# A change to a kernel

A Trainium2 kernel in Tile for eight cores. Each change is traced through the code before it is run; then its result is given, and at the end why.

## The inputs

From the reference program:

~~~python
kernel_name = 'mk_vit_tower_cls_d1_tok_img512_r4_086c2f'
~~~

The reference program's inputs, by name, type and shape, before any split over the cores:

~~~text
x: bfloat16 [64, 2, 104, 104]
cls_tok: bfloat16 [1, 1, 128]
L0_tok_gamma: bfloat16 [10, 104, 104]
L0_tok_beta: bfloat16 [10, 104, 104]
L0_tok_W: bfloat16 [128, 10, 8, 8]
L0_tok_b: bfloat16 [128]
L0_attn_Wq: bfloat16 [128, 128]
L0_attn_Wk: bfloat16 [128, 128]
L0_attn_Wv: bfloat16 [128, 128]
L0_attn_memory0: bfloat16 [128, 128]
L0_ffn_W: bfloat16 [7, 160, 160]
L0_ffn_b: bfloat16 [7, 160]
~~~

## The kernel

This version passes the check below.

~~~python
from concourse import mybir
import concourse.bass as bass
import concourse.tile as tile
import numpy as np
import ml_dtypes
from concourse.replica_groups import logical_to_physical_core_id, CoreAddress, get_dma_mask_from_physical
BF = mybir.dt.bfloat16
F32 = mybir.dt.float32
AL = mybir.AluOpType
AF = mybir.ActivationFunctionType
G = [list(range(8))]
AX = mybir.AxisListType.X
CH = [(0, 4), (4, 7), (7, 11), (11, 13)]
HALF = [(0, 7), (7, 13)]
PIECES = [(0, 7), (7, 13)]
GO = [0, 3, 4, 1, 2]
NPIX = 10.0 * 104 * 104
def input_shard_spec():
    return {}
def _consts():
    bf = ml_dtypes.bfloat16
    ca = np.zeros((128, 288), dtype=bf)
    for p in range(128):
        ca[p, p] = 1
    for s in range(2):
        for b in range(64):
            ca[64 * s + b, 128 + 2 * b + s] = 1
    for g in range(5):
        for c in range(2):
            for s in range(2):
                ca[g * 4 + c * 2 + s, 256 + c * 10 + g * 2 + s] = 1
    cb = np.zeros((128, 976), dtype=bf)
    for q in range(4):
        for k in range(2):
            for s in range(2):
                cb[q * 4 + k * 2 + s, (2 * q + s) * 64:(2 * q + s) * 64 + 64] = 1
    for p in range(128):
        cb[p, 512 + p % 64] = 1
        cb[p, 512 + 64 + p % 64] = 1
    cen = np.eye(128) - 1.0 / 128
    cb[:, 640:768] = cen.astype(bf)
    for b in range(64):
        cb[b, 768 + b] = 1
    cb[:, 832] = 1.0 / 128
    for q in range(4):
        for s in range(2):
            cb[:, 836 + q * 4 + s] = -1
            cb[:, 852 + q * 4 + 2 + s] = 1
    for q in range(16):
        for sx in range(2):
            cb[0, 896 + q * 4 + 2 + sx] = 1
    for c in range(2):
        for i in range(8):
            for j in range(8):
                px = c * 64 + i * 8 + j
                h = 0 if i < 4 else 1
                cb[px, 960 + h] = 1
                if j < 4:
                    cb[px, 960 + 4 + 2 + h] = 1
                else:
                    cb[px, 960 + 8 + 2 + h] = 1
    ct = np.zeros((8, 128, 144), dtype=bf)
    gm = np.ones((8, 128, 5, 13, 2), dtype=bf)
    for r in range(8):
        sr = min(2 * r, 11)
        for s in range(2):
            row = sr + s
            ok = (r <= 5) or (r == 6 and s == 1)
            for half in range(2):
                w = 1.0 if (row == 0 and half == 0) or (row == 12 and half == 1) else 2.0
                ct[r, 64 * s:64 * s + 64, half] = (1 + 2 * w) if ok else 0
                ct[r, 64 * s:64 * s + 64, 2 + half] = -w if ok else 0
            ct[r, 64 * s:64 * s + 64, 4] = 0.0 if ok else 1e30
            for c in range(2):
                for i in range(8):
                    for j in range(8):
                        px = c * 64 + i * 8 + j
                        for g in range(1, 5):
                            down = g >= 3
                            right = g in (2, 4)
                            if down and row == 0 and i < 4:
                                gm[r, px, g, :, s] = 0
                            if (not down) and row == 12 and i >= 4:
                                gm[r, px, g, :, s] = 0
                            if (not right) and j < 4:
                                gm[r, px, g, 0, s] = 0
                            if right and j >= 4:
                                gm[r, px, g, 12, s] = 0
    ct[:, :, 6:136] = gm.reshape(8, 128, 130)
    for r in range(8):
        ct[r, :, 136:136 + r] = 1
    return ca, cb, ct
def kernel(tc, ins, outs):
    nc = tc.nc
    out = outs[0]
    V, S, P, T = nc.vector, nc.scalar, nc.gpsimd, nc.tensor
    ET = mybir.EngineType
    ca_np, cb_np, ct_np = _consts()
    cad = nc.inline_tensor(ca_np, name="cad")
    cbd = nc.inline_tensor(cb_np, name="cbd")
    ctd = nc.inline_tensor(ct_np, name="ctd")
    with tc.sbuf_pool(name="sbuf", bufs=1) as pool, tc.psum_pool(name="pa", bufs=3) as ppa, tc.psum_pool(name="pb", bufs=3) as ppb, tc.psum_pool(name="pm", bufs=2) as pm:
        def sb(shape, dt, name):
            return pool.tile(shape, dt, name=name)
        def A(shape, dt, name):
            return ppa.tile(shape, dt, name=name, tag="a")
        def B(shape, dt, name):
            return ppb.tile(shape, dt, name=name, tag="b")
        def M(shape, dt, name):
            return pm.tile(shape, dt, name=name, tag="m")
        x = ins["x"][:, :, :, :].rearrange("b c i j -> b c (i j)")
        gb_in = [ins[n][:, :, :].rearrange("g i j -> g (i j)") for n in ("L0_tok_gamma", "L0_tok_beta")]
        xs = [sb([128, 8 + 1664 + 8], BF, f"xs{c}") for c in range(2)]
        xm = [t[:, 8:8 + 1664] for t in xs]
        wz = sb([128, 512], BF, "wz")
        gmr = [sb([20, 832], BF, f"gmr{k}") for k in range(2)]
        ca = sb([128, 288], BF, "ca")
        cb = sb([128, 976], BF, "cb")
        ct = sb([128, 144], BF, "ct")
        mi = sb([128, 7, 128], BF, "mi")
        W = sb([128, 640], BF, "W")
        W3 = sb([128, 4, 128], BF, "W3")
        brow = sb([1, 128], BF, "brow")
        ccol = sb([128, 1], BF, "ccol")
        crow = sb([64, 128], BF, "crow")
        wsq = sb([1, 2], F32, "wsq")
        sta = sb([128, 8, 2], F32, "sta")
        Sall = sb([128, 8, 128], BF, "Sall")
        oa = sb([128, 8, 13, 128], BF, "oa")
        o = sb([128, 13, 128], BF, "o")
        GX = {ET.PE, ET.Activation, ET.DVE, ET.Pool, ET.SP}
        def img(c, off, n):
            v = x[:, c, 0:n]
            return bass.AP(v.tensor, v.offset + off, [list(v.ap[0]), [1, n]])
        ncol = len(PIECES)
        with tc.collective(replica_groups=G, shared_outs=[sta[:], Sall[:], oa[:]], sems=2 + 2 * ncol) as cc, tc.manual_schedule(engines=GX):
            sems = cc.sems
            V.memset(xs[0][0:64, 0:424], 0.0)
            V.memset(xs[0][64:128, 0:8], 0.0)
            V.memset(xs[1][64:128, 1256:1680], 0.0)
            V.memset(xs[1][0:64, 1672:1680], 0.0)
            V.memset(xs[1][:, 0:8], 0.0)
            V.memset(xs[0][:, 1672:1680], 0.0)
            V.memset(wz[:], 0.0)
            for arm in tc.SwitchCoreId([ET.SP, ET.Activation], n=128):
                r = arm.logical % 8
                r0 = min(2 * r, 11) * 832
                D = nc.sync.dma_start
                D(out=xm[0][64:128], in_=img(0, r0 + 416, 1664))
                S.dma_start(out=gmr[0][:], in_=gb_in[0][:, r0:r0 + 1664].rearrange("g (s f) -> g s f", s=2))
                if r == 0:
                    D(out=xm[0][0:64, 416:1664], in_=img(0, r0, 1248))
                else:
                    D(out=xm[0][0:64], in_=img(0, r0 - 416, 1664))
                D(out=xm[1][0:64], in_=img(1, r0 - 416, 1664))
                n1 = 1248 if r >= 6 else 1664
                D(out=xm[1][64:128, 0:n1], in_=img(1, r0 + 416, n1))
                D(out=ct[:], in_=ctd[r])
                D(out=W[:], in_=ins["L0_tok_W"][:, :, :, :].rearrange("e c i j -> e (c i j)"))
                D(out=gmr[1][:], in_=gb_in[1][:, r0:r0 + 1664].rearrange("g (s f) -> g s f", s=2))
            P.dma_start(out=ca[:], in_=cad[:])
            nc.sync.dma_start(out=cb[:], in_=cbd[:])
            for i, n in enumerate(["L0_attn_Wq", "L0_attn_Wk", "L0_attn_Wv", "L0_attn_memory0"]):
                nc.sync.dma_start(out=W3[:, (0, 1, 3, 2)[i]], in_=ins[n][:, :])
            P.dma_start(out=crow[:], in_=ins["cls_tok"][0, :, :].broadcast_to([64, 128]))
            gt = sb([128, 5, 16, 2, 2], BF, "gt")
            V.memset(wsq[:], 1.0)
            eps7 = sb([128, 1], F32, "eps7")
            V.memset(eps7[:], 1e-7)
            V.memset(gt[:], 0.0)
            dum = M([128, 512], F32, "dum")
            def warm(n):
                for k in range(n):
                    T.matmul(dum[:], wz[:, 0:128], wz[:], start=True, stop=True)
            warm(7)
            S.activation(wsq[:, 1:2], wsq[:, 0:1], AF.Sqrt)
            ident = ca[:, 0:128]
            perm = ca[:, 128:256]
            selc = [ca[0:20, 256:266], ca[0:20, 266:276]]
            mk = cb[0:16, 0:512].rearrange("p (q b) -> p q b", b=64)
            cen = cb[:, 640:768]
            d64 = cb[:, 768:832]
            o128 = cb[:, 832:833]
            selk = [cb[:, 836:852], cb[:, 852:868]]
            krow = cb[0:1, 896:960]
            wcol = cb[:, 960:972].rearrange("p (k f) -> p k f", k=3)
            pf = sb([128, 8], F32, "pf")
            cf = sb([128, 128], F32, "cf")
            xp = sb([128, 13, 128], BF, "xp")
            xq = [sb([128, 14, 128], BF, f"xq{a}") for a in range(2)]
            def relay(eng, dst, w0, w1, row0, col0, c):
                n = w1 - w0
                base = 8 + row0 * 104 + col0 + 8 * w0
                src = xs[c][:, base:base + 7 * 104 + 8 * n]
                src = bass.AP(src.tensor, src.offset, [list(src.ap[0]), [8, n], [104, 8], [1, 8]])
                d = dst[:, w0:w1, 64 * c:64 * c + 64].rearrange("p w (i j) -> p w i j", i=8)
                (S.copy if eng is S else eng.tensor_copy)(d, src)
            gmx = [sb([20, 13, 64], BF, f"gmx{k}") for k in range(2)]
            def grelay(eng, k):
                eng.tensor_copy(gmx[k][:].rearrange("p w (i j) -> p w i j", j=8), gmr[k][:].rearrange("p (i w j) -> p w i j", i=8, w=13))
            gps = []
            def gtrans(k):
                g = M([128, 13, 10], F32, f"gps{k}")
                for j in range(13):
                    for c in range(2):
                        T.matmul(g[64 * c:64 * c + 64, j], gmx[k][:, j], selc[c], start=True, stop=True)
                gps.append(g)
            gtm = sb([128, 5, 13, 2], BF, "gtm")
            def gview(k):
                return gps[k][:].rearrange("p j (g s) -> p g j s", s=2)
            st = sb([128, 2, 6], F32, "st")
            sqx = sb([128, 2, 128], BF, "sqx")
            (a0, b0), (a1, b1) = HALF
            grelay(P, 0)
            gtrans(0)
            warm(4)
            cls = sb([128, 64], BF, "cls")
            cst = sb([64, 8], F32, "cst")
            cj = sb([64, 128], F32, "cj")
            accs = sb([128, 2, 4], F32, "accs")
            junk = sb([128, 416], BF, "junk")
            for c in range(2):
                relay(V, xp, a0, b0, 4, 0, c)
                relay(V, xq[0], a0, b0 + 1, 0, -4, c)
                relay(V, xq[1], a0, b0 + 1, 8, -4, c)
                if c == 0:
                    relay(V, xp, a1, b1, 4, 0, c)
                    relay(P, xq[0], a1 + 1, b1 + 1, 0, -4, c)
                    relay(P, xq[1], a1 + 1, b1 + 1, 8, -4, c)
                    P.dma_start(out=brow[:], in_=ins["L0_tok_b"][:].unsqueeze(0))
                else:
                    relay(P, xp, a1, b1, 4, 0, c)
                    relay(P, xq[0], a1 + 1, b1 + 1, 0, -4, c)
                    relay(P, xq[1], a1 + 1, b1 + 1, 8, -4, c)
                for h in range(2):
                    v = xs[c][:, 8 + 416 + 416 * h:8 + 832 + 416 * h]
                    S.activation(junk[:], v, AF.Copy, accum_out=accs[:, 0, 2 * c + h:2 * c + h + 1])
                    S.activation(junk[:], v, AF.Square, accum_out=accs[:, 1, 2 * c + h:2 * c + h + 1])
                if c == 0:
                    S.copy(gt[:, :, 0:13, 0, :], gview(0))
            V.tensor_tensor(gtm[:], gview(0), ct[:, 6:136].rearrange("p (g j s) -> p g j s", g=5, s=2), AL.mult)
            S.activation(sqx[:, 0:2], xp[:, 0:13:12], AF.Square)
            grelay(P, 1)
            P.dma_start(out=ccol[:], in_=ins["cls_tok"][0, :, :].rearrange("o e -> e o"), allow_slow_non_contiguous=True)
            gx = sb([128, 5, 13, 64, 2], BF, "gx")
            def trans(h, al, which, d):
                a, b = HALF[h]
                n = b - a
                if which == 0:
                    d[0] = al([128, n, 64, 2], BF, f"pe{h}")
                    for k in range(n):
                        T.matmul(d[0][:, k], xp[:, a + k], perm, is_transpose=True)
                else:
                    q = which - 1
                    d[which] = al([128, n + 1, 64, 2], BF, f"p{q}{h}")
                    for k in range(n + 1):
                        T.matmul(d[which][:, k], xq[q][:, a + k], perm, is_transpose=True)
            def srcs(h, d):
                n = HALF[h][1] - HALF[h][0]
                return [d[0][:, 0:n], d[2][:, 0:n], d[2][:, 1:n + 1], d[1][:, 0:n], d[1][:, 1:n + 1]]
            def gam(h, srcs, g):
                a, b = HALF[h]
                V.tensor_tensor(gx[:, g, a:b], srcs[g], gtm[:, g, a:b].unsqueeze(2).broadcast_to([128, b - a, 64, 2]), AL.mult)
            SS = sb([128, 2, 2, 128], BF, "SS")
            cv = [None] * 4
            def conv(c, al, gs):
                a, b = CH[c]
                if cv[c] is None:
                    cv[c] = al([128, b - a, 128], F32, f"cv{c}")
                for g in gs:
                    T.matmul(cv[c][:].rearrange("p j t -> p (j t)"), WT[:, g], gx[:, g, a:b].rearrange("p j b s -> p j s b"), start=(g == GO[0]), stop=False)
            d0, d1 = {}, {}
            WT = sb([128, 5, 128], BF, "WT")
            WX = sb([128, 2, 128], BF, "WX")
            MP = sb([128, 2, 128], BF, "MP")
            McT, P0cT = MP[:, 0], MP[:, 1]
            WvT = sb([128, 128], BF, "WvT")
            Y = sb([128, 2, 128], BF, "Y")
            Y2 = sb([128, 128], BF, "Y2")
            GT = sb([128, 64], BF, "GT")
            GB = sb([16, 4, 128], BF, "GB")
            vcl = sb([1, 128], BF, "vcl")
            ucl = sb([128, 64], BF, "ucl")
            scl = sb([128, 128], BF, "scl")
            ocl = sb([64, 128], BF, "ocl")
            h2c = sb([64, 128], F32, "h2c")
            ch = sb([64, 4], F32, "ch")
            cjk = sb([64, 128], F32, "cjk")
            tot = sb([128, 2], F32, "tot")
            ms = sb([128, 10], F32, "ms")
            dg = sb([128, 2, 64], BF, "dg")
            srow = sb([16, 64], BF, "srow")
            St = sb([16, 8, 64], BF, "St")
            for q in range(3):
                trans(0, A, q, d0)
            s0 = srcs(0, d0)
            wps = M([128, 5, 128], BF, "wps")
            for g in range(5):
                T.matmul(wps[:, g], W[:, 128 * g:128 * g + 128], ident, is_transpose=True)
            for q in range(3):
                trans(1, B, q, d1)
            s1 = srcs(1, d1)
            gtrans(1)
            tx = M([128, 2, 2, 128], F32, "tx")
            for q in range(2):
                T.matmul(tx[:, 0, q], xp[:, 12 * q], ident, start=True, stop=True)
            for q in range(2):
                T.matmul(tx[:, 1, q], sqx[:, q], ident, start=True, stop=True)
            S.copy(WT[:], wps[:])
            S.copy(gt[:, :, 0:13, 1, :], gview(1))
            S.copy(SS[:], tx[:])
            tps = M([128, 2, 128], BF, "tps")
            T.matmul(tps[:, 0], W3[:, 2], ident, is_transpose=True)
            T.matmul(tps[:, 1], W3[:, 3], ident, is_transpose=True)
            S.copy(WX[:], tps[:])
            sf = M([128, 2, 4], F32, "sf")
            for k in range(2):
                for q in range(2):
                    T.matmul(sf[:, k], SS[:, k, q], wcol[:, q + 1], start=(q == 0), stop=(q == 1))
            for g in GO:
                gam(0, s0, g)
            V.tensor_copy(pf[:], ct[:, 0:8])
            V.tensor_tensor(st[:, :, 0:4].rearrange("p k (c h) -> p k c h", c=2), accs[:].rearrange("p k (c h) -> p k c h", c=2), pf[:, 0:2].unsqueeze(1).unsqueeze(1).broadcast_to([128, 2, 2, 2]), AL.mult)
            V.tensor_tensor(st[:, :, 4:6], sf[:, :, 2:4], pf[:, 2:4].unsqueeze(1).broadcast_to([128, 2, 2]), AL.mult)
            sp = sb([128, 2], F32, "sp")
            V.tensor_reduce(sp[:], st[:], AX, AL.add)
            cc.remote_dma_broadcast_einops(sta[:], sp[:], remote_sem=sems[0], repeat="R p f -> S p R f")
            gam(1, s1, GO[0])
            gam(1, s1, GO[1])
            S.activation(cj[:], crow[:], AF.Copy, scale=1.0 / 128, accum_out=cst[:, 2:3])
            S.activation(cj[:], crow[:], AF.Square, accum_out=cst[:, 1:2])
            P.tensor_scalar(cf[:], cb[:, 512:640], 1.0 / NPIX, None, AL.mult)
            P.tensor_tensor(cst[:, 4:5], cst[:, 2:3], cst[:, 2:3], AL.mult)
            P.tensor_scalar(cst[:, 3:4], cst[:, 1:2], 1.0 / 128, 1e-5, AL.mult, AL.add)
            P.tensor_tensor(cst[:, 5:6], cst[:, 3:4], cst[:, 4:5], AL.subtract)
            P.tensor_copy(cls[:], ccol[:].broadcast_to([128, 64]))
            P.tensor_tensor(mi[:], ident.unsqueeze(1).broadcast_to([128, 7, 128]), ct[:, 136:143].unsqueeze(2).broadcast_to([128, 7, 128]), AL.mult)
            GTp = M([128, 64], F32, "GTp")
            for g in range(5):
                T.matmul(GTp[:], WT[:, g], gt[:, g].rearrange("p j k s -> p (j k s)"), start=(g == 0), stop=False)
            T.matmul(GTp[:], brow[:], krow, start=False, stop=True)
            S.copy(GT[:], GTp[:])
            conv(0, A, GO)
            mps = M([128, 2, 128], F32, "mps")
            T.matmul(mps[:, 0], W3[:, 0], W3[:, 1], start=True, stop=True)
            T.matmul(mps[:, 1], W3[:, 0], WX[:, 0], start=True, stop=True)
            S.copy(Y[:], mps[:])
            GBp = M([16, 4, 128], BF, "GBp")
            for c, (a, b) in enumerate(CH):
                T.matmul(GBp[:, c], GT[:, 4 * a:4 * a + 16], ident, is_transpose=True)
            S.copy(GB[:], GBp[:])
            conv(1, A, GO)
            mp2 = M([128, 3, 128], F32, "mp2")
            T.matmul(mp2[:, 0], Y[:, 0], cen, start=True, stop=True)
            T.matmul(mp2[:, 1], cen, Y[:, 1], start=True, stop=True)
            T.matmul(mp2[:, 2], cen, WX[:, 1], start=True, stop=True)
            S.copy(Y2[:], mp2[:, 0])
            S.copy(P0cT, mp2[:, 1])
            S.activation(WvT[:], mp2[:, 2], AF.Copy, scale=0.01)
            cc.wait_inc(sems[0], 16, acquire=[sta[:]])
            gam(1, s1, GO[2])
            V.tensor_reduce(tot[:], sta[:].rearrange("p r k -> p k r"), AX, AL.add)
            sps = M([128, 512], F32, "sps")
            T.matmul(sps[:, 0:2], cf[:], tot[:], start=True, stop=True)
            S.activation(ms[:, 8:9], sps[:, 0:1], AF.Square)
            S.activation(ms[:, 2:3], sps[:, 1:2], AF.Identity, bias=eps7[:])
            S.copy(ms[:, 0:1], sps[:, 0:1])
            S.activation(ms[:, 1:2], ms[:, 8:9], AF.Sqrt, bias=ms[:, 2:3], scale=-1.0)
            conv(2, A, GO[0:2])
            conv(3, B, GO[0:2])
            gam(1, s1, GO[3])
            V.tensor_scalar(dg[:, 0], d64, ms[:, 0:1], None, AL.mult)
            V.tensor_scalar(dg[:, 1], d64, ms[:, 1:2], None, AL.mult)
            mp3 = M([128, 128], F32, "mp3")
            T.matmul(mp3[:], Y2[:], cen, start=True, stop=True)
            S.copy(McT, mp3[:])
            for k in range(2):
                T.matmul(sps[0:16, 64:128], selk[k], dg[:, k], start=(k == 0), stop=(k == 1))
            S.copy(srow[:], sps[0:16, 64:128])
            conv(2, A, GO[2:4])
            conv(3, B, GO[2:4])
            gam(1, s1, GO[4])
            V.tensor_tensor(St[:], mk, srow[:].unsqueeze(1).broadcast_to([16, 8, 64]), AL.mult)
            V.tensor_tensor(ms[:, 3:4], ms[:, 1:2], ms[:, 1:2], AL.mult)
            V.reciprocal(cst[:, 5:6], cst[:, 5:6])
            V.scalar_tensor_tensor(ms[:, 5:6], ms[:, 3:4], 1e-5, pf[:, 4:5], AL.mult, AL.add)
            V.reciprocal(ms[:, 7:8], ms[:, 3:4])
            epc = ms[:, 5:6]
            P.tensor_scalar(cst[:, 6:7], cst[:, 5:6], 64.0, None, AL.mult)
            conv(2, A, GO[4:5])
            conv(3, B, GO[4:5])
            T.matmul(sps[0:1, 128:256], ccol[:], WvT[:], start=True, stop=True)
            T.matmul(sps[:, 256:320], McT, cls[:], start=True, stop=True)
            hX = sb([128, 13, 128], BF, "hX")
            Ux = sb([128, 13, 128], BF, "Ux")
            sq = sb([128, 13, 128], BF, "sq")
            ht = sb([128, 13, 128], BF, "ht")
            hz = sb([128, 13, 128], BF, "hz")
            vv = sb([128, 13, 128], BF, "vv")
            t1 = sb([128, 13], F32, "t1")
            t2 = sb([128, 13], F32, "t2")
            e2 = sb([128, 13], F32, "e2")
            vs = sb([128, 13], F32, "vs")
            rsd = sb([128, 13], F32, "rsd")
            zd = sb([128, 13], F32, "zd")
            Fb = sb([128, 3, 2, 128], BF, "Fb")
            St_b = sb([128, 128], BF, "St_b")
            T0b = sb([128, 128], BF, "T0b")
            def corr(c):
                n = CH[c][1] - CH[c][0]
                T.matmul(cv[c][:].rearrange("p j t -> p (j t)"), GB[:, c], St[:, 0:2 * n], start=False, stop=True)
            corr(0)
            corr(1)
            corr(2)
            corr(3)
            stp = B([128, 2, 13], F32, "stp")
            vp = [None] * 4
            tp = [None] * 2
            def tok(c):
                a, b = CH[c]
                for j in range(a, b):
                    T.matmul(tp[c // 2][:, j - CH[c // 2 * 2][0]], hX[:, j], ident, is_transpose=True)
                for j in range(a, b):
                    T.matmul(vp[c][:, j - a], hX[:, j], WvT[:], start=True, stop=True)
            def stats(c):
                a, b = CH[c]
                for j in range(a, b):
                    T.matmul(stp[:, 0, j:j + 1], hX[:, j], o128, start=True, stop=True)
                for j in range(a, b):
                    T.matmul(stp[:, 1, j:j + 1], sq[:, j], o128, start=True, stop=True)
            def chain(a, b):
                V.tensor_copy(t1[:, a:b], stp[:, 0, a:b])
                V.tensor_tensor(t1[:, a:b], t1[:, a:b], t1[:, a:b], AL.mult)
                V.scalar_tensor_tensor(t2[:, a:b], stp[:, 1, a:b], epc, t1[:, a:b], AL.add, AL.subtract)
                V.reciprocal(vs[:, a:b], t2[:, a:b])
            def vsc(c):
                a, b = CH[c]
                V.tensor_tensor(vv[:, a:b], vp[c][:], vs[:, a:b].unsqueeze(2).broadcast_to([128, b - a, 128]), AL.mult)
            def hte(eng, c):
                a, b = CH[c]
                q0 = CH[c // 2 * 2][0]
                (S.copy if eng is S else V.tensor_copy)(ht[:, a:b], tp[c // 2][:, a - q0:b - q0])
            def facc(c):
                a, b = CH[c]
                for j in range(a, b):
                    for s in range(2):
                        T.matmul(Fp[s][:], ht[64 * s:64 * s + 64, j], vv[64 * s:64 * s + 64, j], start=(j == 0), stop=(j == b - 1), skip_group_check=True)
            def uproj(c, al):
                a, b = CH[c]
                up = al([128, b - a, 128], F32, f"up{c}")
                T.matmul(up[:].rearrange("p j t -> p (j t)"), McT, hX[:, a:b].rearrange("p j t -> p (j t)"), start=True, stop=True)
                return up
            def hxe(eng, c):
                a, b = CH[c]
                (S.copy if eng is S else V.tensor_copy)(hX[:, a:b], cv[c][:])
            def sqe(eng, c):
                a, b = CH[c]
                if eng is S:
                    S.activation(sq[:, a:b], cv[c][:], AF.Square)
                else:
                    eng.tensor_tensor(sq[:, a:b], hX[:, a:b], hX[:, a:b], AL.mult)
            hxe(S, 0)
            hxe(V, 2)
            sqe(S, 0)
            tp[0] = A([128, 7, 128], BF, "tpA")
            vp[0] = A([128, 4, 128], F32, "vp0")
            hxe(S, 1)
            sqe(S, 1)
            tok(0)
            stats(0)
            hxe(V, 3)
            sqe(V, 2)
            sqe(V, 3)
            vp[1] = A([128, 3, 128], F32, "vp1")
            tok(1)
            stats(1)
            hte(S, 0)
            hte(S, 1)
            chain(0, 7)
            tp[1] = B([128, 6, 128], BF, "tpB")
            vp[2] = B([128, 4, 128], F32, "vp2")
            tok(2)
            stats(2)
            vsc(0)
            hte(S, 2)
            S.activation(vcl[:], sps[0:1, 128:256], AF.Copy, scale=cst[0:1, 6:7])
            S.copy(ucl[:], sps[:, 256:320])
            S.activation(cst[:, 7:8], cst[:, 5:6], AF.Sqrt)
            T.matmul(sps[:, 384:512], crow[0:1], vcl[:], start=True, stop=True)
            S.copy(scl[:], sps[:, 384:512])
            Fp = [M([128, 128], F32, f"Fp{s}") for s in range(2)]
            vp[3] = A([128, 2, 128], F32, "vp3")
            tok(3)
            stats(3)
            facc(0)
            vsc(1)
            chain(7, 13)
            hte(S, 3)
            S.copy(Fb[:, 0, 0], Fp[0][:])
            S.copy(Fb[:, 0, 1], Fp[1][:])
            facc(1)
            vsc(2)
            S.copy(Fb[:, 1, 0], Fp[0][:])
            S.copy(Fb[:, 1, 1], Fp[1][:])
            up0 = uproj(0, A)
            up1 = uproj(1, A)
            vsc(3)
            facc(2)
            S.copy(Fb[:, 2, 0], Fp[0][:])
            S.copy(Fb[:, 2, 1], Fp[1][:])
            facc(3)
            S.copy(T0b[:], Fp[0][:])
            V.tensor_tensor(St_b[:], Fp[1][:], T0b[:], AL.add)
            cc.remote_dma_broadcast_einops(Sall[:], St_b[:], remote_sem=sems[1], repeat="R p f -> S p R f")
            S.copy(Ux[:, 0:4], up0[:])
            V.tensor_copy(Ux[:, 4:7], up1[:])
            up2 = uproj(2, B)
            up3 = uproj(3, B)
            S.copy(Ux[:, 7:11], up2[:])
            V.tensor_copy(Ux[:, 11:13], up3[:])
            S.activation(rsd[:], vs[:], AF.Sqrt)
            S.activation(zd[:], t2[:], AF.Sqrt, scale=ms[:, 7:8])
            for j in range(9, 13):
                P.tensor_scalar(hz[:, j], ht[:, j], zd[:, j:j + 1], None, AL.mult)
            V.tensor_tensor(hz[:, 0:9], ht[:, 0:9], zd[:, 0:9].unsqueeze(2).broadcast_to([128, 9, 128]), AL.mult)
            pos = [None] * 4
            offm = {}
            scal = [A, A, A]
            def scores(c, grp, eng):
                a, b = CH[c]
                n = b - a
                ncols = sum(n - jj for jj in grp) * 64
                scp = A([128, ncols], F32, f"scp{c}_{grp[0]}")
                scs = sb([128, ncols], BF, f"scs{c}_{grp[0]}")
                off = 0
                for jj in grp:
                    w = (n - jj) * 64
                    for s in range(2):
                        T.matmul(scp[64 * s:64 * s + 64, off:off + w], hX[:, a + jj, 64 * s:64 * s + 64], Ux[:, a + jj:b, 64 * s:64 * s + 64], start=True, stop=True)
                    for q in range(jj, n):
                        offm[(c, jj, q)] = (scs, off + 64 * (q - jj))
                    off += w
                (S.copy if eng is S else V.tensor_copy)(scs[:], scp[:])
            def base_(c, al):
                a, b = CH[c]
                n = b - a
                po = al([128, n, 128], F32, f"po{c}")
                pos[c] = po
                for j in range(n):
                    T.matmul(po[:, j], hX[:, a + j], P0cT, start=(j == 0), stop=False)
            def fbase(c):
                a, b = CH[c]
                for j in range(b - a):
                    for s in range(2):
                        T.matmul(pos[c][64 * s:64 * s + 64, j], Ux[:, a + j, 64 * s:64 * s + 64], Fb[:, c - 1, s], start=False, stop=False)
            def apply_(c):
                a, b = CH[c]
                for j in range(b - a):
                    for jj in range(j + 1):
                        scs, off = offm[(c, jj, j)]
                        for s in range(2):
                            T.matmul(pos[c][64 * s:64 * s + 64, j], scs[64 * s:64 * s + 64, off:off + 64], vv[64 * s:64 * s + 64, a + jj], start=False, stop=False)
            def resid(c):
                a, b = CH[c]
                T.matmul(pos[c][:].rearrange("p j t -> p (j t)"), ident, hz[:, a:b].rearrange("p j t -> p (j t)"), start=False, stop=False)
            scores(0, [0, 1], S)
            scores(0, [2, 3], V)
            scores(1, [0, 1, 2], S)
            base_(0, B)
            base_(1, B)
            base_(2, B)
            fbase(1)
            fbase(2)
            scores(2, [0, 1], V)
            scores(2, [2, 3], S)
            scores(3, [0, 1], V)
            apply_(0)
            apply_(1)
            pxp = M([128, 128], F32, "pxp")
            T.matmul(pxp[:], ident, scl[:], start=True, stop=False)
            cc.wait_inc(sems[1], 16, acquire=[Sall[:]])
            for k in range(7):
                T.matmul(pxp[:], mi[:, k], Sall[:, k], start=False, stop=(k == 6))
            Pb = sb([128, 2, 128], BF, "Pb")
            S.copy(Pb[:, 0], pxp[:])
            V.tensor_tensor(Pb[:, 1], pxp[:], T0b[:], AL.add)
            V.tensor_scalar(e2[:], t2[:], 1.28e-3, None, AL.mult)
            bn = sb([128, 13, 6], F32, "bn")
            f = sb([128, 8, 13], F32, "f")
            def pfin(c):
                a, b = CH[c]
                for j in range(b - a):
                    for s in range(2):
                        T.matmul(pos[c][64 * s:64 * s + 64, j], Ux[:, a + j, 64 * s:64 * s + 64], Pb[:, s], start=False, stop=(j == b - a - 1))
            def bstat(c):
                a, b = CH[c]
                for j in range(b - a):
                    V.bn_stats(bn[:, a + j], pos[c][:, j])
            sm = sb([128, 13, 2], F32, "sm")
            def small(a, b):
                q = slice(a, b)
                V.tensor_tensor(sm[:, q], bn[:, q, 1:3], bn[:, q, 4:6], AL.add)
                V.tensor_tensor(f[:, 1, q], bn[:, q, 1], bn[:, q, 4], AL.subtract)
                V.tensor_tensor(f[:, 3, q], sm[:, q, 1], e2[:, q], AL.add)
                V.scalar_tensor_tensor(f[:, 1, q], f[:, 1, q], 32.0, f[:, 1, q], AL.mult, AL.mult)
                V.tensor_tensor(f[:, 3, q], f[:, 3, q], f[:, 1, q], AL.add)
                V.reciprocal(f[:, 3, q], f[:, 3, q])
                S.activation(f[:, 4, q], f[:, 3, q], AF.Sqrt, scale=128.0)
            def small2(a, b):
                q = slice(a, b)
                V.scalar_tensor_tensor(f[:, 5, q], sm[:, q, 0], -0.5, f[:, 4, q], AL.mult, AL.mult)
                V.tensor_tensor(f[:, 4, q], f[:, 4, q], rsd[:, q], AL.add)
            def fin(c, engs):
                a, b = CH[c]
                for j in range(b - a):
                    A_, B_ = f[:, 4, a + j:a + j + 1], f[:, 5, a + j:a + j + 1]
                    if engs[j] is S:
                        S.activation(o[:, a + j], pos[c][:, j], AF.Identity, bias=B_, scale=A_)
                    else:
                        V.tensor_scalar(o[:, a + j], pos[c][:, j], A_, B_, AL.mult, AL.add)
            resid(0)
            pfin(0)
            resid(1)
            pfin(1)
            bstat(0)
            small(0, 4)
            bstat(1)
            small2(0, 4)
            fin(0, [S, S, S, V])
            small(4, 7)
            base_(3, A)
            fbase(3)
            apply_(2)
            apply_(3)
            resid(2)
            pfin(2)
            resid(3)
            pfin(3)
            bstat(2)
            small2(4, 7)
            fin(1, [S, S, V])
            bstat(3)
            small(7, 13)
            small2(7, 13)
            fin(2, [S, V, S, V])
            fin(3, [S, V])
            cp2 = M([64, 128], F32, "cp2")
            T.matmul(cp2[:], cls[:], P0cT, start=True, stop=False)
            T.matmul(cp2[:], ucl[:], scl[:], start=False, stop=True)
            V.scalar_tensor_tensor(h2c[:], cp2[:], cst[:, 7:8], crow[:], AL.mult, AL.add, accum_out=ch[:, 0:1])
            S.activation(cjk[:], h2c[:], AF.Square, accum_out=ch[:, 1:2])
            V.tensor_scalar(ch[:, 0:2], ch[:, 0:2], 1.0 / 128, None, AL.mult)
            V.tensor_tensor(ch[:, 2:3], ch[:, 0:1], ch[:, 0:1], AL.mult)
            V.scalar_tensor_tensor(ch[:, 1:2], ch[:, 1:2], 1e-5, ch[:, 2:3], AL.add, AL.subtract)
            V.reciprocal(ch[:, 1:2], ch[:, 1:2])
            S.activation(ch[:, 2:3], ch[:, 1:2], AF.Sqrt)
            V.scalar_tensor_tensor(ch[:, 3:4], ch[:, 0:1], -1.0, ch[:, 2:3], AL.mult, AL.mult)
            V.tensor_scalar(ch[:, 2:3], ch[:, 2:3], 1.0, None, AL.add)
            V.tensor_scalar(ocl[:], h2c[:], ch[:, 2:3], ch[:, 3:4], AL.mult, AL.add)
            outv = out[:, :, :]
            for arm in tc.SwitchCoreId([ET.Pool, ET.SP], n=128):
                me = arm.logical % 8
                base = arm.logical - me
                tgt = logical_to_physical_core_id(base, 0)
                if me == 0:
                    cc.wait_entry_barrier(synchronizes=[oa[:]])
                    def store(eng, src, r, a, b):
                        if r == 6:
                            eng.dma_start(out=outv[:, 157 + a:157 + b, :], in_=src[64:128, a:b])
                            return
                        t0 = 1 + 26 * r
                        dst = outv[:, t0:t0 + 26, :].rearrange("b (s t) e -> s b t e", s=2)[:, :, a:b, :].rearrange("s b t e -> s b (t e)")
                        eng.dma_start(out=dst, in_=src[:, a:b].rearrange("p t e -> p (t e)"))
                    for k, (a, b) in enumerate(PIECES):
                        store(nc.sync, o, 0, a, b)
                        for far in range(2):
                            rs = [1, 2, 3] if not far else [4, 5, 6]
                            tot_inc = 0
                            for r in rs:
                                m = get_dma_mask_from_physical(logical_to_physical_core_id(base + r, 0), tgt)
                                tot_inc += bin(m).count("1")
                            cc.wait_inc(sems[2 + 2 * k + far], tot_inc, acquire=[oa[:, rs[0]:rs[-1] + 1, a:b]])
                            for r in rs:
                                store(nc.sync if r % 2 else P, oa[:, r], r, a, b)
                    nc.sync.dma_start(out=outv[:, 0, :], in_=ocl[:])
                elif me <= 6:
                    far = 1 if me >= 4 else 0
                    myp = logical_to_physical_core_id(arm.logical, 0)
                    pa = CoreAddress.from_physical(tgt)
                    mask = get_dma_mask_from_physical(myp, tgt)
                    for k, (a, b) in enumerate(PIECES):
                        cc.remote_dma(oa[:, me, a:b], o[:, a:b], remote_sem=sems[2 + 2 * k + far], pid=pa.pnc, routing_id=pa.rid, dma_engine_mask=mask)
~~~

## The check

Each version is built for the chip and then run in the instruction-level simulator with its race detector on. The run must end, and the outputs must be finite and agree with the reference within bounds. A version can fail by a data race, a semaphore race, a deadlock, NaN or inf, wrong values, a read of memory that it has not written, or a refusal by the build. The simulator fills memory that was never written with NaN and refuses most reads of bytes that still belong to an earlier tile. Tile gives a tile its slot at its first write; tiles of one tag take their slots in the order in which the code first writes them, while other ready work may be reordered; a deadlock over slots is found when the kernel is built.

## Change 1, to the kernel above

~~~diff
--- before.py
+++ after.py
@@ -200,14 +200,15 @@
                 eng.tensor_copy(gmx[k][:].rearrange("p w (i j) -> p w i j", j=8), gmr[k][:].rearrange("p (i w j) -> p w i j", i=8, w=13))
             gps = []
             def gtrans(k):
-                g = M([128, 13, 10], F32, f"gps{k}")
+                gf = M([128, 160], F32, f"gps{k}")
+                g = gf[:, 0:130].rearrange("p (j k) -> p j k", k=10)
                 for j in range(13):
                     for c in range(2):
                         T.matmul(g[64 * c:64 * c + 64, j], gmx[k][:, j], selc[c], start=True, stop=True)
-                gps.append(g)
+                gps.append((g, gf))
             gtm = sb([128, 5, 13, 2], BF, "gtm")
             def gview(k):
-                return gps[k][:].rearrange("p j (g s) -> p g j s", s=2)
+                return gps[k][0].rearrange("p j (g s) -> p g j s", s=2)
             st = sb([128, 2, 6], F32, "st")
             sqx = sb([128, 2, 128], BF, "sqx")
             (a0, b0), (a1, b1) = HALF
@@ -219,6 +220,7 @@
             cj = sb([64, 128], F32, "cj")
             accs = sb([128, 2, 4], F32, "accs")
             junk = sb([128, 416], BF, "junk")
+            junkv = sb([128, 416], BF, "junkv")
             for c in range(2):
                 relay(V, xp, a0, b0, 4, 0, c)
                 relay(V, xq[0], a0, b0 + 1, 0, -4, c)
@@ -232,14 +234,17 @@
                     relay(P, xp, a1, b1, 4, 0, c)
                     relay(P, xq[0], a1 + 1, b1 + 1, 0, -4, c)
                     relay(P, xq[1], a1 + 1, b1 + 1, 8, -4, c)
+                if c == 1:
+                    S.activation(sqx[:, 0:2], xp[:, 0:13:12], AF.Square)
                 for h in range(2):
                     v = xs[c][:, 8 + 416 + 416 * h:8 + 832 + 416 * h]
-                    S.activation(junk[:], v, AF.Copy, accum_out=accs[:, 0, 2 * c + h:2 * c + h + 1])
-                    S.activation(junk[:], v, AF.Square, accum_out=accs[:, 1, 2 * c + h:2 * c + h + 1])
+                    i = 2 * c + h
+                    if c == 0:
+                        V.tensor_scalar(junkv[:], v, 1.0, 0.0, AL.mult, AL.add, accum_out=accs[:, 0, i:i + 1])
+                    S.activation(junk[:], v, AF.Square, accum_out=accs[:, 1, i:i + 1])
                 if c == 0:
                     S.copy(gt[:, :, 0:13, 0, :], gview(0))
             V.tensor_tensor(gtm[:], gview(0), ct[:, 6:136].rearrange("p (g j s) -> p g j s", g=5, s=2), AL.mult)
-            S.activation(sqx[:, 0:2], xp[:, 0:13:12], AF.Square)
             grelay(P, 1)
             P.dma_start(out=ccol[:], in_=ins["cls_tok"][0, :, :].rearrange("o e -> e o"), allow_slow_non_contiguous=True)
             gx = sb([128, 5, 13, 64, 2], BF, "gx")
@@ -297,28 +302,32 @@
             wps = M([128, 5, 128], BF, "wps")
             for g in range(5):
                 T.matmul(wps[:, g], W[:, 128 * g:128 * g + 128], ident, is_transpose=True)
-            for q in range(3):
-                trans(1, B, q, d1)
-            s1 = srcs(1, d1)
-            gtrans(1)
             tx = M([128, 2, 2, 128], F32, "tx")
             for q in range(2):
                 T.matmul(tx[:, 0, q], xp[:, 12 * q], ident, start=True, stop=True)
             for q in range(2):
                 T.matmul(tx[:, 1, q], sqx[:, q], ident, start=True, stop=True)
+            for q in range(3):
+                trans(1, B, q, d1)
+            s1 = srcs(1, d1)
+            gtrans(1)
+            sf = gps[1][1][:, 130:138].rearrange("p (k f) -> p k f", k=2)
             S.copy(WT[:], wps[:])
+            S.copy(SS[:], tx[:])
+            for h in range(2):
+                v = xs[1][:, 8 + 416 + 416 * h:8 + 832 + 416 * h]
+                S.activation(junk[:], v, AF.Copy, accum_out=accs[:, 0, 2 + h:3 + h])
             S.copy(gt[:, :, 0:13, 1, :], gview(1))
-            S.copy(SS[:], tx[:])
             tps = M([128, 2, 128], BF, "tps")
             T.matmul(tps[:, 0], W3[:, 2], ident, is_transpose=True)
             T.matmul(tps[:, 1], W3[:, 3], ident, is_transpose=True)
             S.copy(WX[:], tps[:])
-            sf = M([128, 2, 4], F32, "sf")
             for k in range(2):
                 for q in range(2):
                     T.matmul(sf[:, k], SS[:, k, q], wcol[:, q + 1], start=(q == 0), stop=(q == 1))
             for g in GO:
                 gam(0, s0, g)
+            conv(0, A, GO[0:3])
             V.tensor_copy(pf[:], ct[:, 0:8])
             V.tensor_tensor(st[:, :, 0:4].rearrange("p k (c h) -> p k c h", c=2), accs[:].rearrange("p k (c h) -> p k c h", c=2), pf[:, 0:2].unsqueeze(1).unsqueeze(1).broadcast_to([128, 2, 2, 2]), AL.mult)
             V.tensor_tensor(st[:, :, 4:6], sf[:, :, 2:4], pf[:, 2:4].unsqueeze(1).broadcast_to([128, 2, 2]), AL.mult)
@@ -327,12 +336,7 @@
             cc.remote_dma_broadcast_einops(sta[:], sp[:], remote_sem=sems[0], repeat="R p f -> S p R f")
             gam(1, s1, GO[0])
             gam(1, s1, GO[1])
-            S.activation(cj[:], crow[:], AF.Copy, scale=1.0 / 128, accum_out=cst[:, 2:3])
-            S.activation(cj[:], crow[:], AF.Square, accum_out=cst[:, 1:2])
             P.tensor_scalar(cf[:], cb[:, 512:640], 1.0 / NPIX, None, AL.mult)
-            P.tensor_tensor(cst[:, 4:5], cst[:, 2:3], cst[:, 2:3], AL.mult)
-            P.tensor_scalar(cst[:, 3:4], cst[:, 1:2], 1.0 / 128, 1e-5, AL.mult, AL.add)
-            P.tensor_tensor(cst[:, 5:6], cst[:, 3:4], cst[:, 4:5], AL.subtract)
             P.tensor_copy(cls[:], ccol[:].broadcast_to([128, 64]))
             P.tensor_tensor(mi[:], ident.unsqueeze(1).broadcast_to([128, 7, 128]), ct[:, 136:143].unsqueeze(2).broadcast_to([128, 7, 128]), AL.mult)
             GTp = M([128, 64], F32, "GTp")
@@ -340,7 +344,7 @@
                 T.matmul(GTp[:], WT[:, g], gt[:, g].rearrange("p j k s -> p (j k s)"), start=(g == 0), stop=False)
             T.matmul(GTp[:], brow[:], krow, start=False, stop=True)
             S.copy(GT[:], GTp[:])
-            conv(0, A, GO)
+            conv(0, A, GO[3:5])
             mps = M([128, 2, 128], F32, "mps")
             T.matmul(mps[:, 0], W3[:, 0], W3[:, 1], start=True, stop=True)
             T.matmul(mps[:, 1], W3[:, 0], WX[:, 0], start=True, stop=True)
@@ -349,6 +353,11 @@
             for c, (a, b) in enumerate(CH):
                 T.matmul(GBp[:, c], GT[:, 4 * a:4 * a + 16], ident, is_transpose=True)
             S.copy(GB[:], GBp[:])
+            S.activation(cj[:], crow[:], AF.Copy, scale=1.0 / 128, accum_out=cst[:, 2:3])
+            S.activation(cj[:], crow[:], AF.Square, accum_out=cst[:, 1:2])
+            P.tensor_tensor(cst[:, 4:5], cst[:, 2:3], cst[:, 2:3], AL.mult)
+            P.tensor_scalar(cst[:, 3:4], cst[:, 1:2], 1.0 / 128, 1e-5, AL.mult, AL.add)
+            P.tensor_tensor(cst[:, 5:6], cst[:, 3:4], cst[:, 4:5], AL.subtract)
             conv(1, A, GO)
             mp2 = M([128, 3, 128], F32, "mp2")
             T.matmul(mp2[:, 0], Y[:, 0], cen, start=True, stop=True)
@@ -359,6 +368,7 @@
             S.activation(WvT[:], mp2[:, 2], AF.Copy, scale=0.01)
             cc.wait_inc(sems[0], 16, acquire=[sta[:]])
             gam(1, s1, GO[2])
+            gam(1, s1, GO[3])
             V.tensor_reduce(tot[:], sta[:].rearrange("p r k -> p k r"), AX, AL.add)
             sps = M([128, 512], F32, "sps")
             T.matmul(sps[:, 0:2], cf[:], tot[:], start=True, stop=True)
@@ -368,7 +378,7 @@
             S.activation(ms[:, 1:2], ms[:, 8:9], AF.Sqrt, bias=ms[:, 2:3], scale=-1.0)
             conv(2, A, GO[0:2])
             conv(3, B, GO[0:2])
-            gam(1, s1, GO[3])
+            gam(1, s1, GO[4])
             V.tensor_scalar(dg[:, 0], d64, ms[:, 0:1], None, AL.mult)
             V.tensor_scalar(dg[:, 1], d64, ms[:, 1:2], None, AL.mult)
             mp3 = M([128, 128], F32, "mp3")
@@ -379,7 +389,6 @@
             S.copy(srow[:], sps[0:16, 64:128])
             conv(2, A, GO[2:4])
             conv(3, B, GO[2:4])
-            gam(1, s1, GO[4])
             V.tensor_tensor(St[:], mk, srow[:].unsqueeze(1).broadcast_to([16, 8, 64]), AL.mult)
             V.tensor_tensor(ms[:, 3:4], ms[:, 1:2], ms[:, 1:2], AL.mult)
             V.reciprocal(cst[:, 5:6], cst[:, 5:6])
@@ -413,7 +422,8 @@
             corr(1)
             corr(2)
             corr(3)
-            stp = B([128, 2, 13], F32, "stp")
+            stb = B([128, 512], F32, "stb")
+            stp = stb[:, 0:26].rearrange("p (k j) -> p k j", k=2)
             vp = [None] * 4
             tp = [None] * 2
             def tok(c):
@@ -429,8 +439,7 @@
                 for j in range(a, b):
                     T.matmul(stp[:, 1, j:j + 1], sq[:, j], o128, start=True, stop=True)
             def chain(a, b):
-                V.tensor_copy(t1[:, a:b], stp[:, 0, a:b])
-                V.tensor_tensor(t1[:, a:b], t1[:, a:b], t1[:, a:b], AL.mult)
+                S.activation(t1[:, a:b], stp[:, 0, a:b], AF.Square)
                 V.scalar_tensor_tensor(t2[:, a:b], stp[:, 1, a:b], epc, t1[:, a:b], AL.add, AL.subtract)
                 V.reciprocal(vs[:, a:b], t2[:, a:b])
             def vsc(c):
@@ -445,6 +454,10 @@
                 for j in range(a, b):
                     for s in range(2):
                         T.matmul(Fp[s][:], ht[64 * s:64 * s + 64, j], vv[64 * s:64 * s + 64, j], start=(j == 0), stop=(j == b - 1), skip_group_check=True)
+            def tacc(c):
+                a, b = CH[c]
+                for j in range(a, b):
+                    T.matmul(Tp[:], ht[:, j], vv[:, j], start=(j == 0), stop=(j == 12))
             def uproj(c, al):
                 a, b = CH[c]
                 up = al([128, b - a, 128], F32, f"up{c}")
@@ -459,81 +472,72 @@
                     S.activation(sq[:, a:b], cv[c][:], AF.Square)
                 else:
                     eng.tensor_tensor(sq[:, a:b], hX[:, a:b], hX[:, a:b], AL.mult)
-            hxe(S, 0)
-            hxe(V, 2)
-            sqe(S, 0)
+            for c in range(4):
+                if c == 3:
+                    pass
+                hxe(S, c)
+            for c in range(3):
+                sqe(V, c)
+            sqe(P, 3)
             tp[0] = A([128, 7, 128], BF, "tpA")
             vp[0] = A([128, 4, 128], F32, "vp0")
-            hxe(S, 1)
-            sqe(S, 1)
             tok(0)
             stats(0)
-            hxe(V, 3)
-            sqe(V, 2)
-            sqe(V, 3)
             vp[1] = A([128, 3, 128], F32, "vp1")
             tok(1)
             stats(1)
+            chain(0, 7)
             hte(S, 0)
             hte(S, 1)
-            chain(0, 7)
             tp[1] = B([128, 6, 128], BF, "tpB")
             vp[2] = B([128, 4, 128], F32, "vp2")
             tok(2)
+            vp[3] = stb[:, 256:512].rearrange("p (j e) -> p j e", j=2)
+            tok(3)
             stats(2)
+            stats(3)
             vsc(0)
+            chain(7, 13)
             hte(S, 2)
+            hte(S, 3)
+            Tp = M([128, 128], F32, "Tp")
+            tacc(0)
+            up0 = uproj(0, A)
+            vsc(1)
+            vsc(2)
+            tacc(1)
+            for j in (11, 12):
+                S.activation(vv[:, j], vp[3][:, j - 11], AF.Copy, scale=vs[:, j:j + 1])
+            tacc(2)
+            tacc(3)
+            S.copy(St_b[:], Tp[:])
+            cc.remote_dma_broadcast_einops(Sall[:], St_b[:], remote_sem=sems[1], repeat="R p f -> S p R f")
+            up1 = uproj(1, A)
+            up2 = uproj(2, A)
+            V.tensor_copy(Ux[:, 0:4], up0[:])
+            up3 = uproj(3, A)
+            S.activation(zd[:], t2[:], AF.Sqrt, scale=ms[:, 7:8])
+            S.copy(Ux[:, 4:7], up1[:])
+            V.tensor_copy(Ux[:, 7:11], up2[:])
+            S.copy(Ux[:, 11:13], up3[:])
+            for j in range(9, 13):
+                P.tensor_scalar(hz[:, j], ht[:, j], zd[:, j:j + 1], None, AL.mult)
             S.activation(vcl[:], sps[0:1, 128:256], AF.Copy, scale=cst[0:1, 6:7])
             S.copy(ucl[:], sps[:, 256:320])
-            S.activation(cst[:, 7:8], cst[:, 5:6], AF.Sqrt)
             T.matmul(sps[:, 384:512], crow[0:1], vcl[:], start=True, stop=True)
             S.copy(scl[:], sps[:, 384:512])
-            Fp = [M([128, 128], F32, f"Fp{s}") for s in range(2)]
-            vp[3] = A([128, 2, 128], F32, "vp3")
-            tok(3)
-            stats(3)
-            facc(0)
-            vsc(1)
-            chain(7, 13)
-            hte(S, 3)
-            S.copy(Fb[:, 0, 0], Fp[0][:])
-            S.copy(Fb[:, 0, 1], Fp[1][:])
-            facc(1)
-            vsc(2)
-            S.copy(Fb[:, 1, 0], Fp[0][:])
-            S.copy(Fb[:, 1, 1], Fp[1][:])
-            up0 = uproj(0, A)
-            up1 = uproj(1, A)
-            vsc(3)
-            facc(2)
-            S.copy(Fb[:, 2, 0], Fp[0][:])
-            S.copy(Fb[:, 2, 1], Fp[1][:])
-            facc(3)
-            S.copy(T0b[:], Fp[0][:])
-            V.tensor_tensor(St_b[:], Fp[1][:], T0b[:], AL.add)
-            cc.remote_dma_broadcast_einops(Sall[:], St_b[:], remote_sem=sems[1], repeat="R p f -> S p R f")
-            S.copy(Ux[:, 0:4], up0[:])
-            V.tensor_copy(Ux[:, 4:7], up1[:])
-            up2 = uproj(2, B)
-            up3 = uproj(3, B)
-            S.copy(Ux[:, 7:11], up2[:])
-            V.tensor_copy(Ux[:, 11:13], up3[:])
-            S.activation(rsd[:], vs[:], AF.Sqrt)
-            S.activation(zd[:], t2[:], AF.Sqrt, scale=ms[:, 7:8])
-            for j in range(9, 13):
-                P.tensor_scalar(hz[:, j], ht[:, j], zd[:, j:j + 1], None, AL.mult)
-            V.tensor_tensor(hz[:, 0:9], ht[:, 0:9], zd[:, 0:9].unsqueeze(2).broadcast_to([128, 9, 128]), AL.mult)
             pos = [None] * 4
             offm = {}
             scal = [A, A, A]
-            def scores(c, grp, eng):
-                a, b = CH[c]
-                n = b - a
-                ncols = sum(n - jj for jj in grp) * 64
-                scp = A([128, ncols], F32, f"scp{c}_{grp[0]}")
-                scs = sb([128, ncols], BF, f"scs{c}_{grp[0]}")
+            def scores(grps, eng):
+                ncols = sum((CH[c][1] - CH[c][0] - jj) * 64 for c, jj in grps)
+                nm = f"{grps[0][0]}_{grps[0][1]}"
+                scp = A([128, ncols], F32, f"scp{nm}")
+                scs = sb([128, ncols], BF, f"scs{nm}")
                 off = 0
-                for jj in grp:
+                for c, jj in grps:
+                    a, b = CH[c]
+                    n = b - a
                     w = (n - jj) * 64
                     for s in range(2):
                         T.matmul(scp[64 * s:64 * s + 64, off:off + w], hX[:, a + jj, 64 * s:64 * s + 64], Ux[:, a + jj:b, 64 * s:64 * s + 64], start=True, stop=True)
@@ -563,19 +567,34 @@
             def resid(c):
                 a, b = CH[c]
                 T.matmul(pos[c][:].rearrange("p j t -> p (j t)"), ident, hz[:, a:b].rearrange("p j t -> p (j t)"), start=False, stop=False)
-            scores(0, [0, 1], S)
-            scores(0, [2, 3], V)
-            scores(1, [0, 1, 2], S)
+            scores([(0, 0), (0, 1)], S)
+            scores([(0, 2), (0, 3)], V)
+            scores([(1, 0), (1, 1), (1, 2)], S)
+            Fp = [M([128, 128], F32, f"Fp{s}") for s in range(2)]
+            facc(0)
+            S.copy(Fb[:, 0, 0], Fp[0][:])
+            S.copy(Fb[:, 0, 1], Fp[1][:])
             base_(0, B)
+            facc(1)
+            V.tensor_copy(Fb[:, 1, 0], Fp[0][:])
+            V.tensor_copy(Fb[:, 1, 1], Fp[1][:])
+            for j in range(0, 9):
+                V.tensor_scalar(hz[:, j], ht[:, j], zd[:, j:j + 1], None, AL.mult)
             base_(1, B)
+            facc(2)
+            S.copy(Fb[:, 2, 0], Fp[0][:])
+            S.copy(Fb[:, 2, 1], Fp[1][:])
             base_(2, B)
+            facc(3)
+            S.copy(T0b[:], Fp[0][:])
+            apply_(0)
             fbase(1)
+            apply_(1)
+            scores([(2, 0), (2, 1)], V)
+            scores([(2, 2), (2, 3), (3, 0), (3, 1)], S)
+            S.activation(rsd[:], vs[:], AF.Sqrt)
+            S.activation(cst[:, 7:8], cst[:, 5:6], AF.Sqrt)
             fbase(2)
-            scores(2, [0, 1], V)
-            scores(2, [2, 3], S)
-            scores(3, [0, 1], V)
-            apply_(0)
-            apply_(1)
             pxp = M([128, 128], F32, "pxp")
             T.matmul(pxp[:], ident, scl[:], start=True, stop=False)
             cc.wait_inc(sems[1], 16, acquire=[Sall[:]])
~~~

### Trace

1. Hunks in order.
 - `gtrans` makes a [128,160] F32 tile on tag "m". Columns 0:130 serve as `g`, and 130:138 later serve as `sf`.
 - New SBUF tile `junkv` (832 bytes per partition). The c=0 sums move to V, the c=1 sums move later on S, and `sqx` moves into the loop.
 - `tx` is written before `trans(1)` and `gtrans(1)`, and the separate `sf` tile goes.
 - `conv(0)` is split 3+2. The `cst` work comes later. `gam(1)` for GO[3] and GO[4] comes earlier.
 - `stp` and `vp[3]` become views of one B tile, `stb`. `chain` squares on S.
 - `tacc` forms the total in `Tp`. The `Fp` work moves behind the broadcast.
 - `hxe` is all on S, and `sqe` is on V and P. `uproj` is all on A.
 - `scores` takes a list of (c, jj). `hz`, `rsd`, `cst[:,7:8]`, `fbase` and `apply_` move.

2. Do the c=0 sums keep their value? `V.tensor_scalar(junkv[:], v, 1.0, 0.0, AL.mult, AL.add, accum_out=accs[:, 0, i:i + 1])` computes v*1+0, with i=0 and 1. Adding is the last operation and 0.0 is neutral, so a sum results whether 0.0 is an addend or a seed. The accumulator is F32 and only junk is BF. Columns 2 and 3 come from `accs[:, 0, 2 + h:3 + h]` on `xs[1]`, with the same slice bounds as before, ahead of the `st` product. All eight entries of `accs` are written.

3. Is `sqx` early? It reads `xp[:,0:13:12]`, columns 0 and 12, both channel halves. At c=1, `relay(V, xp, a0, b0, ...)` and `relay(P, xp, a1, b1, ...)` precede it in the code, and c=0 wrote the other halves. Every byte has a writer first.

4. `sf` shares a bank with the second transposed table. The 26 `gtrans(1)` matmuls are each start and stop. `S.copy(gt[:, :, 0:13, 1, :], gview(1))` precedes the `sf` matmuls in the code, so Tile orders them. For k=0: q=0 starts at columns 130:134 and q=1 adds. For k=1: a new start at 134:138. The Trainium skill on PSUM says `first_mm` clears bits of the whole bank but not data, so finished k=0 columns keep their values. The groups are not open together.

5. Tag "m", two slots, through the front: dum, gps0, wps, tx, gps1, tps, GTp. wps takes dum's place, since the last `warm(4)` is earlier. tx needs gps0 released by the c=0 `S.copy` and the `gtm` product, both earlier. gps1 needs wps released by `S.copy(WT[:], wps[:])`, which stands after `gtrans(1)` in the text but on S. Does S wait there for something behind `gtrans(1)` on PE? S's preceding work, such as `sqx`, the sums and the c=0 `S.copy`, is all written before `gtrans(1)`, and the copy needs only the wps transposes; no cycle. GTp follows the V read of `sf` or the WX copy, neither needing GTp.

6. Convolutions. `conv(0, A, GO[0:3])` runs g=0,3,4, then `GO[3:5]` gives 1,2; start is only on g=0 and `corr(0)` stops. `gam(0)` for all g is before. For half 1, order GO[0..4] stays ahead of each `conv(2)`/`conv(3)` use. cv0 takes pe0's slot, freed by `gam(0,s0,0)`. cv3 takes pe1's, freed by `gam(1,s1,GO[0])`.

7. `cst`. The two S sums and three P operations now follow the GB copy, still before `V.reciprocal(cst[:, 5:6], ...)`, `cst[:,6:7]` and the Sqrt into `cst[:,7:8]`. That Sqrt precedes `cp2`'s reader.

8. `stb`: [128,512] F32 is exactly 2 KiB. stp occupies columns 0:26 and vp3 256:512. PE issues `tok(3)`, `stats(2)`, `stats(3)` after `chain(0,7)`. Each matmul is start and stop, so nothing accumulates across the clears. PE against S or V in this bank is one tensor, which Tile serializes by bank. `chain` on V has a single PSUM input, `stp[:,1]`; t1 and epc are SBUF. `vp[3][:, j - 11]` for j=11,12 gives rows 0,1, scaled by `vs[:, j:j+1]`: the value `vsc(3)` gave.

9. `sqe(P, 3)` reads `hX` in SBUF and writes `sq`, no PSUM operand on P. `cv` tiles are now read only by `hxe`, so tpA, vp0, vp1 take the slots of cv0, cv1, cv2 and vp2 takes cv3's. stb and tpB take p01's and p11's, after GO[2] and GO[4].

10. `tacc`: j=0 starts, j=12 stops, 128 rows contracted at once. The earlier total was the two 64-row halves added, so `St_b` has the same sum. Writers before use: `vsc(0)`, `vsc(1)`, `vsc(2)`, S for 11,12; `hte` for all four. `T0b` still comes from Fp[0] after `facc(3)`, before `Pb[:, 1]`.

11. Does `Tp` wait for ever on tag "m"? At that point sps and mp3 hold the two slots. sps is still wanted: `S.activation(vcl[:], sps[0:1, 128:256], ...)` stands behind `S.copy(St_b[:], Tp[:])` on S. Were `Tp` bound to sps's slot, S and PE would block each other. mp3 is dead after `S.copy(McT, mp3[:])`, well before. Tile allocates from a pool of free slots, so mp3's slot serves. A fixed rotation would hang here (sps in slot 0, mp3 in 1, Tp in 0), but nothing printed calls for rotation. This stays the largest residual doubt.

12. Later "m": Fp0 and Fp1 take the slots of sps (after the scl copy) and Tp (after St_b). pxp and cp2 follow once `T0b` and the Fb copies have read. `facc(3)` writes Fp[1] unread, which only delays its release.

13. A: up0 takes tpA's slot after `hte(S,0)` and `hte(S,1)`. up1 and up2 take vp0's and vp1's after `vsc(0)` and `vsc(1)`. up3 takes up0's after `V.tensor_copy(Ux[:, 0:4], up0[:])`, written before it. The five scp tiles each have a copy straight behind them, then po3. B: po0, po1, po2 take vp2, stb, tpB, all read earlier. No reader sits behind its successor.

14. `scores`: widths 448, 192, 384, 448, and one tile of four blocks, (2+1+2+1)*64=384, all at most 512 columns. For (3,0) in the mixed list, a=11, n=2, off=192, and `offm[(3,0,0)]`, `offm[(3,0,1)]` give 192 and 256. For (3,1) off=320. `apply_(0)` and `apply_(1)` come after their lists; `apply_(2)` and `apply_(3)` after both later ones.

15. `fbase(1)`, `fbase(2)` and `fbase(3)` read Fb[:,0], Fb[:,1] and Fb[:,2], all copied before them, after facc(0), facc(1), facc(2) respectively. PE's next `facc` must wait for those reads of Fp, an order Tile makes. `hz` 0..8 on V and 9..12 on P cover 13 tokens before `resid(0)`, with `zd` set earlier. `rsd` precedes `small2`.

16. Weighing: each moved read has its writer first, and shared banks hold no overlapping open groups. The riskiest new access is the first write of `Tp` while sps is live, closed by `S.copy(McT, mp3[:])` freeing the other slot. A slot deadlock there is the main alternative. The forecast is a pass.

Verdict before the run: it passes the check (chance of passing: 75 in 100).

### Result

The version passed the check.

## Why change 1 passed

A near version deadlocked:

~~~text
concourse.bass_interp.DeadlockException: Deadlock detected!
Tile cv0_1377 (needed by I-1378, InstMatmult from kernel.py::276) is waiting for a slot of tag 'a' of pool 'pa' (bufs=3); all of that tag's slots are held by p00_1285, p10_1294, pe0_1277.
If the tiles on a line above must be live at the same time, raise bufs= for their tag or give some of them another tag.
Core 0, ins I-1379, InstMatmult from kernel.py::276 deadlocked waiting for instruction I-1378, InstMatmult from kernel.py::276 to start in instruction I-1379
Core 0, ins I-1380, InstMatmult from kernel.py::276 deadlocked waiting for instruction I-1379, InstMatmult from kernel.py::276 to start in instruction I-1380
[cut]
~~~

From that version to this one:

~~~diff
--- before.py
+++ after.py
@@ -326,7 +326,7 @@
                 for q in range(2):
                     T.matmul(sf[:, k], SS[:, k, q], wcol[:, q + 1], start=(q == 0), stop=(q == 1))
-            conv(0, A, GO[0:3])
             for g in GO:
                 gam(0, s0, g)
+            conv(0, A, GO[0:3])
             V.tensor_copy(pf[:], ct[:, 0:8])
             V.tensor_tensor(st[:, :, 0:4].rearrange("p k (c h) -> p k c h", c=2), accs[:].rearrange("p k (c h) -> p k c h", c=2), pf[:, 0:2].unsqueeze(1).unsqueeze(1).broadcast_to([128, 2, 2, 2]), AL.mult)
@@ -594,4 +594,5 @@
             scores([(2, 2), (2, 3), (3, 0), (3, 1)], S)
             S.activation(rsd[:], vs[:], AF.Sqrt)
+            S.activation(cst[:, 7:8], cst[:, 5:6], AF.Sqrt)
             fbase(2)
             pxp = M([128, 128], F32, "pxp")
~~~

The place that could most easily have broken is the first write of `cv0`. It is the fourth tile of tag "a", and `bufs=3` is already filled by pe0, p00 and p10. Only `gam(0, s0, g)` reads those three. `cv0` therefore needs at least `gam(0, s0, 0)`, which ends pe0's reads, to run first. The same calls write the `gx[:, g, 0:4]` that `conv(0, A, GO[0:3])` reads for g=0, 3, 4.

In this version the loop `for g in GO: gam(0, s0, g)` stands above the conv. The conv then depends on gam, both for its data and for its slot, and nothing points back.

The near version put the conv above the loop. Its message says `cv0_1377` waits while p00_1285, p10_1294 and pe0_1277 hold every slot. Gam could not release them. With the conv written first, gam's writes of `gx` for g=0, 3, 4 become writes after the conv's reads and must wait for a matmul that has no slot. The calls for g=1 and 2, the only readers of p10, write slices that this conv does not read, but they are written behind the other three on V, and the message shows p10 still held. The message prints the slot half; the `gx` half is cut and is likely, from the code.

The rule, from the code, Tile's dependency tracking and the message: where no other slot of the tag can come free, the readers that free a slot must not come after the tile's own first user in any dependency. Tile finds this while building, so the near version reaches no chip. The other differing line, the Sqrt into `cst[:, 7:8]`, touches no tile of tag "a" and has no part in the printed message.

The trace in hindsight. Step 6 decided the case: it states that half 0's gam calls precede the conv and that pe0's slot is "freed by `gam(0,s0,0)`". It did not spell out the second dependency, through `gx`, that turns the reverse order into a cycle. The widths 448, 192, 384, 448 and 384 and the offsets 192, 256 and 320 recount. Step 11 rested on allocation from a pool of free slots rather than fixed rotation; the pass settles that `Tp` gets a slot while sps is live.

To carry over. When a matmul that first writes a PSUM tile is moved earlier, check that the reads freeing its slot do not come after it in any dependency, above all where those reading instructions also write what the matmul consumes.
